# A change to a kernel

A Trainium2 kernel in Tile. Each change is traced through the code before it is run; then its result is given, and at the end why.

## The inputs

The reference program's inputs, by name, type and shape:

~~~text
x: float32 [4, 192, 128, 128]
L0_conv_w_qkv: float32 [768, 192, 1, 1]
L0_conv_w_dw: float32 [768, 1, 3, 3]
L0_conv_w_proj: float32 [192, 192, 1, 1]
L0_conv_w_fc1: float32 [12, 192, 1, 1]
L0_conv_b_fc1: float32 [12]
L0_conv_w_fc2: float32 [192, 12, 1, 1]
L0_conv_b_fc2: float32 [192]
L0_conv_temperature: float32 [8, 1, 1]
L1_conv_pos_w: float32 [192, 1, 3, 3]
L1_conv_pos_b: float32 [192]
L1_conv_qkv_w: float32 [576, 192]
L1_conv_proj_w: float32 [192, 192]
~~~

## The kernel

This version passes the check below.

~~~python
from contextlib import ExitStack
import concourse.bass as bass
import concourse.tile as tile
from concourse import mybir
from concourse._compat import with_exitstack
F32 = mybir.dt.float32
BF16 = mybir.dt.bfloat16
AF = mybir.ActivationFunctionType
ALU = mybir.AluOpType
AX = mybir.AxisListType
B, C, H, W = 4, 192, 128, 128
HEADS0 = 8
CH0 = C // HEADS0
RED = 12
NPX = H * W
HALF = 96
G = 64
NG = 3
RB = 4
NB = H // RB
PX = RB * W
RING = 12
RING_K, RING_V = 16, 20
NT = 9
HD1 = 32
NS = NG * NT * 4
GT = NT * 4
QR = 28
def segments(row, n=RB):
    out, done = [], 0
    while done < n:
        slot = (row + done) % RING
        length = min(n - done, RING - slot)
        out.append((slot, length, done))
        done += length
    return out
def dwconv_taps(nc, out, ring, w, row, start):
    slot = row % RING
    start(out, ring[:, slot : slot + RB, 1 : W + 1])
    for t in range(NT):
        if t == 4:
            continue
        dy, dx = t // 3 - 1, t % 3
        for slot, n, o in segments(row + dy):
            nc.vector.scalar_tensor_tensor(
                out[:, o : o + n, :],
                ring[:, slot : slot + n, dx : dx + W],
                w[:, t : t + 1],
                out[:, o : o + n, :],
                ALU.mult,
                ALU.add,
            )
def rows3(t):
    return t.rearrange("p (r w) -> p r w", w=W)
@with_exitstack
def channel_attention_then_dilated_attention(ctx: ExitStack, tc: tile.TileContext, d, out: bass.AP):
    nc = tc.nc
    x = d["x"]
    const = ctx.enter_context(tc.tile_pool(name="const", bufs=1))
    dram = ctx.enter_context(tc.tile_pool(name="dram", bufs=1, space=bass.MemoryType.DRAM))
    def load(pool, name):
        t = pool.tile(list(d[name].shape), d[name].dtype, tag=name, name=name)
        nc.sync.dma_start(t, d[name])
        return t
    wp1 = load(const, "wp1")
    mix1, mix2, biases = [], [], []
    for b in range(B):
        mix1.append(const.tile([128, C], F32, tag=f"mix1{b}", name=f"mix1{b}"))
        mix2.append(const.tile([128, C], F32, tag=f"mix2{b}", name=f"mix2{b}"))
        nc.sync.dma_start(mix2[b][0:G], d["wp2"])
    for p in range(B // 2):
        biases.append(const.tile([128, NG], F32, tag=f"bias{p}", name=f"bias{p}"))
    qk_dram = dram.tile([B, 2 * C, H, W], F32, tag="qk_dram", name="qk_dram")
    v_dram = dram.tile([B, C, H, W], F32, tag="v_dram", name="v_dram")
    mix_dram = dram.tile([B, C, C], F32, tag="mix_dram", name="mix_dram")
    project(tc, d, x, load, qk_dram, v_dram, biases)
    channel_attention(tc, d, load, qk_dram, mix_dram, mix1, mix2)
    second_pass(tc, d, x, load, wp1, mix1, mix2, biases, v_dram, out)
def project(tc, d, x, load, qk_dram, v_dram, biases):
    nc = tc.nc
    with ExitStack() as ctx:
        wts = ctx.enter_context(tc.tile_pool(name="p1w", bufs=1))
        rings = ctx.enter_context(tc.tile_pool(name="p1r", bufs=1))
        xs_p = ctx.enter_context(tc.tile_pool(name="p1x", bufs=4))
        u_p = ctx.enter_context(tc.tile_pool(name="p1u", bufs=4))
        v_p = ctx.enter_context(tc.tile_pool(name="p1v", bufs=6))
        junk_p = ctx.enter_context(tc.tile_pool(name="p1j", bufs=2))
        st = ctx.enter_context(tc.tile_pool(name="p1s", bufs=2))
        ps_u = ctx.enter_context(tc.tile_pool(name="p1pu", bufs=6, space=bass.MemoryType.PSUM))
        ps_g = ctx.enter_context(tc.tile_pool(name="p1pg", bufs=2, space=bass.MemoryType.PSUM))
        wx, wx2, dwv = load(wts, "wx"), load(wts, "wx2"), load(wts, "dwv")
        wl, wl2, dwl = load(wts, "wl"), load(wts, "wl2"), load(wts, "dwl")
        wprojI, wprojT = load(wts, "eye"), load(wts, "wprojT")
        fc1T, bfc1, fc2T, bfc2 = (load(wts, n) for n in ("fc1T", "bfc1", "fc2T", "bfc2"))
        nc.vector.tensor_add(wprojI, wprojI, wprojT)
        ring = rings.tile([128, 3, RING, W + 2], F32, tag="ring", name="ring")
        nc.gpsimd.memset(ring, 0.0)
        for p in range(B // 2):
            im0 = 2 * p
            xsum = st.tile([128, 3, NB], F32, tag="xsum", name=f"xsum{p}")
            xcol = st.tile([128, 3, 2, H], F32, tag="xcol", name=f"xcol{p}")
            xrow = st.tile([128, 3, 3], F32, tag="xrow", name=f"xrow{p}")
            nc.gpsimd.memset(xrow, 0.0)
            if p:
                nc.gpsimd.memset(ring[:, :, RING - 1, :], 0.0)
            for i in range(NB + 1):
                if i < NB:
                    rows = slice(i * RB, (i + 1) * RB)
                    xt = xs_p.tile([128, 3, PX], F32, tag="xt", name=f"xt{p}_{i}")
                    nc.sync.dma_start(
                        xt[:, 0:2, :], x[im0 : im0 + 2, 0:128, rows, :].rearrange("b c h w -> c b (h w)")
                    )
                    for im in range(2):
                        nc.sync.dma_start(
                            xt[im * G : (im + 1) * G, 2, :], x[im0 + im, 128:C, rows, :].rearrange("c h w -> c (h w)")
                        )
                    slot = i * RB % RING
                    us = [u_p.tile([128, 3, PX], F32, tag="us", name=f"us{p}_{i}_{im}") for im in range(2)]
                    for mt in range(3):
                        cols = slice(mt * 128, (mt + 1) * 128)
                        pus = [ps_u.tile([128, PX], F32, tag="pu", name=f"pu{p}_{i}_{mt}_{im}") for im in range(2)]
                        for im in range(2):
                            nc.tensor.matmul(pus[im], wx[:, cols], xt[:, im, :], start=True, stop=False)
                        for im in range(2):
                            half = slice(im * G, (im + 1) * G)
                            nc.tensor.matmul(pus[im], wx2[half, cols], xt[half, 2, :], start=False, stop=True)
                        for im in range(2):
                            nc.scalar.copy(us[im][:, mt, :], pus[im])
                    for im in range(2):
                        nc.sync.dma_start(
                            qk_dram[im0 + im, :, rows, :].rearrange("(m c) h w -> c m (h w)", c=128), us[im]
                        )
                    pus = [ps_u.tile([128, PX], F32, tag="pu", name=f"pv{p}_{i}_{im}") for im in range(3)]
                    for im in range(2):
                        nc.tensor.matmul(pus[im], wx[:, 2 * C : 2 * C + 128], xt[:, im, :], start=True, stop=False)
                    for im in range(2):
                        half = slice(im * G, (im + 1) * G)
                        nc.tensor.matmul(
                            pus[im], wx2[half, 2 * C : 2 * C + 128], xt[half, 2, :], start=False, stop=True
                        )
                    for im in range(2):
                        half = slice(im * G, (im + 1) * G)
                        nc.tensor.matmul(pus[2][half], wx[:, 2 * C + 128 :], xt[:, im, :], start=True, stop=False)
                    for im in range(2):
                        half = slice(im * G, (im + 1) * G)
                        nc.tensor.matmul(
                            pus[2][half], wx2[half, 2 * C + 128 :], xt[half, 2, :], start=False, stop=True
                        )
                    for k in range(3):
                        nc.scalar.copy(ring[:, k, slot : slot + RB, 1 : W + 1], rows3(pus[k]))
                    for k in range(3):
                        junk = junk_p.tile([128, PX], F32, tag="junk", name=f"jx{p}_{i}_{k}")
                        nc.scalar.activation(junk, xt[:, k, :], AF.Copy, accum_out=xsum[:, k, i : i + 1])
                        nc.gpsimd.tensor_copy(
                            xcol[:, k, :, rows].rearrange("p c r -> p r c"), rows3(xt[:, k, :])[:, :, 0 : W : W - 1]
                        )
                    if i == 0:
                        nc.vector.tensor_reduce(xrow[:, :, 2:3], xt[:, :, 0:W], AX.X, ALU.add)
                    if i == NB - 1:
                        nc.vector.tensor_reduce(xrow[:, :, 0:1], xt[:, :, PX - W : PX], AX.X, ALU.add)
                if i == 0:
                    continue
                j = i - 1
                if i == NB:
                    nc.gpsimd.memset(ring[:, :, H % RING, :], 0.0)
                vts = v_p.tile([128, 3, PX], F32, tag="vts", bufs=3, name=f"v{p}_{j}")
                for k in range(3):
                    dwconv_taps(
                        nc,
                        rows3(vts[:, k, :]),
                        ring[:, k],
                        dwv[:, k, :],
                        j * RB,
                        lambda o, a, k=k: nc.scalar.activation(o, a, AF.Copy, scale=dwv[:, k, 4:5]),
                    )
                rows = slice(j * RB, (j + 1) * RB)
                nc.sync.dma_start(
                    v_dram[im0 : im0 + 2, 0:128, rows, :].rearrange("b c h w -> c b (h w)"), vts[:, 0:2, :]
                )
                for im in range(2):
                    nc.sync.dma_start(
                        v_dram[im0 + im, 128:C, rows, :].rearrange("c h w -> c (h w)"), vts[im * G : (im + 1) * G, 2, :]
                    )
            gate_bias(nc, st, ps_g, p, xsum, xcol, xrow, wl, wl2, dwl, fc1T, bfc1, fc2T, bfc2, wprojI, biases[p])
def gate_bias(nc, st, ps_g, p, xsum, xcol, xrow, wl, wl2, dwl, fc1T, bfc1, fc2T, bfc2, wprojI, bias):
    small = lambda shape, name: st.tile(shape, F32, tag=name, name=f"{name}{p}")
    tot = small([128, 3], "tot")
    nc.vector.reduce_sum(tot, xsum, axis=AX.X)
    col = small([128, 3, 2], "col")
    nc.vector.reduce_sum(col, xcol, axis=AX.X)
    reach = small([128, 3, 3, 3], "reach")
    cut = small([128, 3, 3, 2], "cut")
    nc.vector.tensor_sub(reach[:, :, :, 1], tot.unsqueeze(2).to_broadcast([128, 3, 3]), xrow)
    for e, c in enumerate((1, 0)):
        nc.vector.tensor_copy(cut[:, :, :, e], col[:, :, c : c + 1].to_broadcast([128, 3, 3]))
        nc.vector.tensor_sub(cut[:, :, 0, e], cut[:, :, 0, e], xcol[:, :, c, H - 1])
        nc.vector.tensor_sub(cut[:, :, 2, e], cut[:, :, 2, e], xcol[:, :, c, 0])
        nc.vector.tensor_sub(reach[:, :, :, 2 * e], reach[:, :, :, 1], cut[:, :, :, e])
    taps = lambda a: a.rearrange("p y x -> p (y x)")
    lt = small([HALF, 2, 2, NT], "lt")
    for im in range(2):
        half = slice(im * G, (im + 1) * G)
        pl = ps_g.tile([HALF, 2, NT], F32, tag="pg", name=f"pl{p}_{im}")
        for m in range(2):
            cols = slice(m * HALF, (m + 1) * HALF)
            nc.tensor.matmul(pl[:, m, :], wl[:, cols], taps(reach[:, im]), start=True, stop=False)
            nc.tensor.matmul(pl[:, m, :], wl2[half, cols], taps(reach[half, 2]), start=False, stop=True)
        nc.vector.tensor_mul(lt[:, :, im, :], pl, dwl)
    pool = small([HALF, 2, 2], "pool")
    nc.vector.reduce_sum(pool, lt, axis=AX.X)
    nc.vector.tensor_scalar_mul(pool, pool, 1.0 / NPX)
    pf = ps_g.tile([RED, 2], F32, tag="pg", name=f"pf{p}")
    for s in range(2):
        nc.tensor.matmul(pf, fc1T[:, s, :], pool[:, s, :], start=s == 0, stop=s == 1)
    hid = small([RED, 2], "hid")
    nc.vector.tensor_scalar(hid, pf, bfc1, 0.0, ALU.add, ALU.max)
    pf2 = ps_g.tile([HALF, 2, 2], F32, tag="pg", name=f"pf2{p}")
    for m in range(2):
        nc.tensor.matmul(pf2[:, m, :], fc2T[:, m * HALF : (m + 1) * HALF], hid, start=True, stop=True)
    gate, sig = small([HALF, 2, 2], "gate"), small([HALF, 2, 2], "sig")
    nc.vector.tensor_add(gate, pf2, bfc2.unsqueeze(2).to_broadcast([HALF, 2, 2]))
    nc.scalar.activation(sig, gate, AF.Sigmoid)
    nc.vector.tensor_mul(gate, gate, sig)
    pb = ps_g.tile([128, NG], F32, tag="pg", name=f"pb{p}")
    for im in range(2):
        half = slice(im * G, (im + 1) * G)
        for to, cols in ((pb[:, im : im + 1], slice(0, 128)), (pb[half, 2:3], slice(128, C))):
            for s in range(2):
                nc.tensor.matmul(to, wprojI[:, s, cols], gate[:, s, im : im + 1], start=s == 0, stop=s == 1)
    nc.vector.tensor_copy(bias, pb)
def channel_attention(tc, d, load, qk_dram, mix_dram, mix1, mix2):
    nc = tc.nc
    with ExitStack() as ctx:
        wts = ctx.enter_context(tc.tile_pool(name="paw", bufs=1))
        band_p = ctx.enter_context(tc.tile_pool(name="pab", bufs=4))
        u_p = ctx.enter_context(tc.tile_pool(name="pau", bufs=3))
        q_p = ctx.enter_context(tc.tile_pool(name="paq", bufs=1))
        k_p = ctx.enter_context(tc.tile_pool(name="pak", bufs=1))
        st = ctx.enter_context(tc.tile_pool(name="pas", bufs=2))
        fin = ctx.enter_context(tc.tile_pool(name="paf", bufs=1))
        ps_c = ctx.enter_context(tc.tile_pool(name="papc", bufs=4, space=bass.MemoryType.PSUM))
        ps_g = ctx.enter_context(tc.tile_pool(name="papg", bufs=2, space=bass.MemoryType.PSUM))
        ps_s = ctx.enter_context(tc.tile_pool(name="paps", bufs=2, space=bass.MemoryType.PSUM))
        same, fold, ones = load(wts, "same"), load(wts, "fold"), load(wts, "ones")
        wph, tempr = load(wts, "wph"), load(wts, "temp")
        logits = fin.tile([CH0, B, HEADS0, CH0], F32, tag="logits", name="logits")
        nq = fin.tile([CH0, B, HEADS0], F32, tag="nq", name="nq")
        nk = fin.tile([CH0, B, HEADS0, CH0], F32, tag="nk", name="nk")
        def convolved(hd, which, pool):
            c0 = which * C + hd * CH0
            full = pool.tile([128, B, W, CH0], F32, tag="conv", name=f"conv{which}_{hd}")
            stats = st.tile([128, B, CH0, 6], F32, tag=f"stats{which}", name=f"stats{which}_{hd}")
            for c4 in range(0, CH0, 4):
                band = band_p.tile([128, 4, 3, 128], F32, tag="band", name=f"band{which}_{hd}_{c4}")
                nc.sync.dma_start(band, d["bands"][:, c0 + c4 : c0 + c4 + 4])
                u = u_p.tile([128, 4, B, W], F32, tag="u", name=f"u{which}_{hd}_{c4}")
                for b in range(B):
                    nc.sync.dma_start(
                        u[:, :, b, :], qk_dram[b, c0 + c4 : c0 + c4 + 4].rearrange("c h w -> h c w")
                    )
                for c in range(4):
                    pc = ps_c.tile([128, B, W], F32, tag="pc", name=f"pc{which}_{hd}_{c4}_{c}")
                    nc.tensor.matmul(pc, band[:, c, 1, :], u[:, c], start=True, stop=False)
                    nc.tensor.matmul(
                        pc[:, :, 1:W], band[:, c, 0, :], u[:, c, :, 0 : W - 1], start=False, stop=False
                    )
                    nc.tensor.matmul(
                        pc[:, :, 0 : W - 1], band[:, c, 2, :], u[:, c, :, 1:W], start=False, stop=True
                    )
                    nc.scalar.copy(full[:, :, :, c4 + c], pc)
                    for b in range(B):
                        nc.vector.bn_stats(stats[:, b, c4 + c, :], pc[:, b, :])
            flat = stats.rearrange("p b c s -> p (b c) s")
            sq = st.tile([128, B, CH0], F32, tag=f"sq{which}", name=f"sq{which}_{hd}")
            sqf = sq.rearrange("p b c -> p (b c)")
            nc.vector.tensor_mul(flat[:, :, 1:5:3], flat[:, :, 1:5:3], flat[:, :, 1:5:3])
            nc.vector.tensor_add(sqf, flat[:, :, 1], flat[:, :, 4])
            nc.vector.tensor_scalar_mul(sqf, sqf, float(W // 2))
            nc.vector.tensor_add(sqf, sqf, flat[:, :, 2])
            nc.vector.tensor_add(sqf, sqf, flat[:, :, 5])
            return full, sq
        def products(hd, q, sq, k, sk):
            gram = ps_g.tile([HALF, B, HALF], F32, tag="gram", name=f"gram{hd}")
            for b in range(B):
                for w in range(0, W, 4):
                    four = lambda a: a[:, b, w : w + 4, :].rearrange("p w c -> p (w c)")
                    nc.tensor.matmul(gram[:, b, :], four(q), four(k), start=w == 0, stop=w + 4 == W)
            kept = st.tile([HALF, B, CH0, 4], F32, tag="kept", name=f"kept{hd}")
            nc.vector.tensor_mul(
                kept,
                gram.rearrange("p b (w c) -> p b c w", w=4),
                same.unsqueeze(1).unsqueeze(1).to_broadcast([HALF, B, CH0, 4]),
            )
            part = st.tile([HALF, B * CH0], F32, tag="part", name=f"part{hd}")
            nc.vector.reduce_sum(part, kept.rearrange("p b c w -> p (b c) w"), axis=AX.X)
            sm = ps_s.tile([CH0, 2 * B * CH0 + B], F32, tag="sm", name=f"sm{hd}")
            nc.tensor.matmul(sm[:, : B * CH0], fold, part, start=True, stop=True)
            nc.tensor.matmul(
                sm[:, B * CH0 : 2 * B * CH0], ones[:, :CH0], sk.rearrange("p b c -> p (b c)"), start=True, stop=True
            )
            for b in range(B):
                nc.tensor.matmul(
                    sm[:, 2 * B * CH0 + b : 2 * B * CH0 + b + 1], sq[:, b, :], ones[:, :1], start=True, stop=True
                )
            by_image = lambda a: a.rearrange("p (b c) -> p b c", b=B)
            nc.vector.tensor_copy(logits[:, :, hd, :], by_image(sm[:, : B * CH0]))
            nc.vector.tensor_copy(nk[:, :, hd, :], by_image(sm[:, B * CH0 : 2 * B * CH0]))
            nc.vector.tensor_copy(nq[:, :, hd], sm[:, 2 * B * CH0 :])
        for hd in range(HEADS0):
            q, sq = convolved(hd, 0, q_p)
            k, sk = convolved(hd, 1, k_p)
            products(hd, q, sq, k, sk)
        for n in (nq, nk):
            flat = n.rearrange("p b h -> p (b h)") if n is nq else n.rearrange("p b h c -> p (b h c)")
            nc.scalar.activation(flat, flat, AF.Sqrt)
            nc.vector.tensor_scalar_max(flat, flat, 1e-12)
            nc.vector.reciprocal(flat, flat)
        nc.vector.tensor_mul(nq, nq, tempr.unsqueeze(1).to_broadcast([CH0, B, HEADS0]))
        nh = B * HEADS0
        rows = logits.rearrange("p b h c -> p (b h) c")
        wide = lambda a: a.unsqueeze(2).to_broadcast([CH0, nh, CH0])
        nc.vector.tensor_mul(rows, rows, nk.rearrange("p b h c -> p (b h) c"))
        nc.vector.tensor_mul(rows, rows, wide(nq.rearrange("p b h -> p (b h)")))
        top, tot = fin.tile([CH0, nh], F32, tag="top", name="top"), fin.tile([CH0, nh], F32, tag="tot", name="tot")
        nc.vector.tensor_reduce(top, rows, AX.X, ALU.max)
        nc.vector.tensor_sub(rows, rows, wide(top))
        nc.scalar.activation(rows, rows, AF.Exp)
        nc.vector.reduce_sum(tot, rows, axis=AX.X)
        nc.vector.reciprocal(tot, tot)
        nc.vector.tensor_mul(rows, rows, wide(tot))
        for b in range(B):
            mixed = fin.tile([CH0, HEADS0, C], F32, tag="mixed", bufs=2, name=f"mixed{b}")
            for hd in range(0, HEADS0, 2):
                pm = ps_c.tile([128, B, W], F32, tag="pc", name=f"pm{b}_{hd}")
                two = pm.rearrange("p b w -> p (b w)")[:CH0, : 2 * C].rearrange("p (h o) -> p h o", h=2)
                for e in range(2):
                    nc.tensor.matmul(two[:, e, :], logits[:, b, hd + e, :], wph[:, hd + e, :], start=True, stop=True)
                nc.vector.tensor_copy(mixed[:, hd : hd + 2, :], two)
            nc.sync.dma_start(mix_dram[b].rearrange("(h c) o -> c h o", c=CH0), mixed)
            nc.sync.dma_start(mix1[b], mix_dram[b, 0:128, :])
            nc.sync.dma_start(mix2[b][G:128], mix_dram[b, 128:C, :])
def second_pass(tc, d, x, load, wp1, mix1, mix2, biases, v_dram, out):
    nc = tc.nc
    with ExitStack() as ctx:
        pool = lambda name, bufs, **kw: ctx.enter_context(tc.tile_pool(name=name, bufs=bufs, **kw))
        wts, rings = pool("p2w", 1), pool("p2r", 1)
        in_p, y_p, w7, w5, w4, w2, w1 = (
            pool(f"p2{c}", n) for c, n in (("x", 2), ("y", 4), ("c", 7), ("a", 5), ("b", 4), ("d", 2), ("e", 1))
        )
        psum = lambda name, bufs: pool(name, bufs, space=bass.MemoryType.PSUM)
        ps_c, ps_e, ps_q, ps_y, ps_s, ps_t = (
            psum(f"p2p{c}", n) for c, n in (("c", 2), ("e", 2), ("q", 1), ("y", 1), ("s", 1), ("t", 1))
        )
        wq1, wq2, wo, posw, posb = (load(wts, n) for n in ("wq1", "wq2", "wo", "posw", "posb"))
        pick, order, spread, ident16 = (load(wts, n) for n in ("pick", "order", "spread", "ident16"))
        nc.vector.tensor_scalar_add(posw[:, :, 4], posw[:, :, 4], 1.0)
        hring = rings.tile([128, 3, RING, W + 2], F32, tag="hring", name="hring")
        kring = rings.tile([128, NG, RING_K, W + 6], F32, tag="kring", name="kring")
        vring = rings.tile([128, NG, RING_V, W + 6], F32, tag="vring", name="vring")
        nc.gpsimd.memset(hring, 0.0)
        mm = nc.tensor.matmul
        work, tiles = [], {}
        halves2 = [slice(0, G), slice(G, 128)]
        def at(t, f, *args):
            work.append((t, len(work), f, args))
        def runs(n, dy, size, reflect):
            p, i = divmod(n, NB)
            out = []
            for o in range(RB):
                r = i * RB + o + dy
                if not 0 <= r < H:
                    if not reflect:
                        continue
                    r = -r if r < 0 else 2 * (H - 1) - r
                slot = (p * H + r) % size
                if out and out[-1][0] + out[-1][1] == slot and out[-1][2] + out[-1][1] == o:
                    out[-1][1] += 1
                else:
                    out.append([slot, 1, o])
            return out
        def loads(n):
            p, i = divmod(n, NB)
            rows = slice(i * RB, (i + 1) * RB)
            t = tiles["in", n] = in_p.tile([128, 6, PX], F32, tag="in", name=f"in{n}")
            for e, of in enumerate((x, v_dram)):
                of = of[2 * p : 2 * p + 2, :, rows, :]
                nc.sync.dma_start(t[:, 2 * e : 2 * e + 2, :], of[:, 0:128].rearrange("b c h w -> c b (h w)"))
                nc.sync.dma_start(t[halves2[e], 4:6, :], of[:, 128:C].rearrange("b c h w -> c b (h w)"))
        def plan_h(n):
            p, i = divmod(n, NB)
            slot = n * RB % RING
            def product(m, j):
                if j == 0:
                    tiles["ph", n, m] = ps_c.tile([128, PX], F32, tag="pc", name=f"ph{n}_{m}")
                ps, t = tiles["ph", n, m], tiles["in", n]
                for im in range(2):
                    if m < 2 and m != im:
                        continue
                    w = (wp1, mix1[2 * p + im], mix2[2 * p + im])[j]
                    to, cols = (ps, slice(0, 128)) if m < 2 else (ps[halves2[im]], slice(128, C))
                    mm(to, w[:, cols], t[:, 2 * j + im, :], start=j == 0, stop=j == 2)
                if j == 2:
                    nc.scalar.activation(
                        hring[:, m, slot : slot + RB, 1 : W + 1],
                        rows3(tiles.pop(("ph", n, m))),
                        AF.Identity,
                        bias=biases[p][:, m : m + 1],
                    )
            for m in range(3):
                for j in range(3):
                    at(n + 0.6 + 0.4 * (3 * m + j) / 9, product, m, j)
        def plan_conv(n):
            slot = n * RB % RING
            def centre(k):
                if k == 0:
                    tiles["y", n] = y_p.tile([128, 3, PX], F32, tag="y", name=f"y{n}")
                acc = tiles["pa", n, k] = ps_y.tile([128, PX], F32, tag="pa", name=f"pa{n}_{k}")
                nc.scalar.activation(
                    rows3(acc),
                    hring[:, k, slot : slot + RB, 1 : W + 1],
                    AF.Identity,
                    bias=posb[:, k : k + 1],
                    scale=posw[:, k, 4:5],
                )
            def tap(k, t, last):
                acc = rows3(tiles["pa", n, k])
                to = rows3(tiles["y", n][:, k, :]) if last else acc
                for slot, length, o in runs(n, t // 3 - 1, RING, False):
                    nc.vector.scalar_tensor_tensor(
                        to[:, o : o + length, :],
                        hring[:, k, slot : slot + length, t % 3 : t % 3 + W],
                        posw[:, k, t : t + 1],
                        acc[:, o : o + length, :],
                        ALU.mult,
                        ALU.add,
                    )
            for k in range(3):
                at(n + 2 + (8 * k + 0.2) / 24, centre, k)
                for j, t in enumerate((0, 1, 2, 6, 7, 8, 3, 5)):
                    at(n + 2 + (8 * k + j + 0.9) / 24, tap, k, t, j == 7)
        def project(to, n, col, j):
            y = tiles["y", n]
            for im in range(2):
                half = halves2[im]
                if j == 0:
                    mm(to[half], wq1[:, col : col + G], y[:, im, :], start=True, stop=False)
                else:
                    mm(to[half], wq2[half, col : col + G], y[half, 2, :], start=False, stop=True)
        def plan_kv(n):
            def product(which, g, j):
                if j == 0:
                    tiles["pkv", n, which, g] = ps_c.tile([128, PX], F32, tag="pc", name=f"pkv{n}_{which}_{g}")
                ps = tiles["pkv", n, which, g]
                project(ps, n, which * C + g * G, j)
                if j == 0:
                    return
                del tiles["pkv", n, which, g]
                ring, size = (kring, RING_K) if which == 1 else (vring, RING_V)
                slot, pad = n * RB % size, g + 1
                rows = ring[:, g, slot : slot + RB, :]
                nc.scalar.copy(rows[:, :, 3 : 3 + W], rows3(ps))
                nc.gpsimd.tensor_copy(rows[:, :, 3 - pad : 3], rows[:, :, 3 + pad : 3 : -1])
                nc.gpsimd.tensor_copy(rows[:, :, 3 + W : 3 + W + pad], rows[:, :, W + 1 : W + 1 - pad : -1])
            for which in (1, 2):
                for g in range(NG):
                    for j in range(2):
                        at(n + 3 + 0.42 * (6 * (which - 1) + 2 * g + j) / 12, product, which, g, j)
        def windows(ring, size, n, g, t):
            dil = g + 1
            dy, dx = (t // 3 - 1) * dil, (t % 3 - 1) * dil
            for slot, length, o in runs(n, dy, size, True):
                yield ring[:, g, slot : slot + length, 3 + dx : 3 + dx + W], slice(o * W, (o + length) * W)
        def plan_scores(n):
            t0 = n + 4.65
            def query(g):
                q = tiles["q", n, g] = ps_q.tile([128, PX], F32, tag="q", name=f"q{n}_{g}")
                for j in range(2):
                    project(q, n, g * G, j)
            def prod(g, t):
                q = tiles["q", n, g]
                to = tiles["prod", n, g, t] = w7.tile([128, PX], F32, tag="prod", name=f"prod{n}_{g}_{t}")
                for win, px in windows(kring, RING_K, n, g, t):
                    nc.vector.tensor_mul(rows3(to[:, px]), rows3(q[:, px]), win)
            def pick_sums(row):
                if row == 0:
                    tiles["sc", n] = ps_s.tile([128, PX], F32, tag="sc", name=f"sc{n}")
                for k in range(4 * row, min(4 * row + 4, NG * NT)):
                    quad = k % 4
                    mm(
                        tiles["sc", n][quad * 32 : (quad + 1) * 32, :],
                        pick[:, QR - 4 * row : QR - 4 * row + 32],
                        tiles.pop(("prod", n, *divmod(k, NT))),
                        start=row == 0,
                        stop=k + 4 >= NG * NT,
                    )
            for g in range(NG):
                at(t0 + (NT * g + 0.1) / 27, query, g)
                for t in range(NT):
                    at(t0 + (NT * g + t + 0.5) / 27, prod, g, t)
            for row in range(7):
                at(t0 + min(4 * row + 4.8, 28.0) / 27, pick_sums, row)
        def plan_softmax(n):
            t0 = n + 5.65
            nh = RB * NG
            by_tap = lambda a: a.rearrange("p r (g t f) -> p (r g) t f", t=NT, f=4)
            over = lambda a: a.rearrange("p r (g t f) -> p (r g) f t", t=NT, f=4)
            wide = lambda a: a.unsqueeze(2).to_broadcast([128, nh, NT, 4])
            whole = lambda a: a.rearrange("p r (g c) -> p (r g) c", c=GT)
            part = lambda s: tiles["parts", n][:, :, :, s, :].rearrange("p r g c -> p (r g) c")
            def reorder():
                s_sb = w1.tile([128, PX], F32, tag="s_sb", name=f"s{n}")
                nc.scalar.copy(s_sb, tiles.pop(("sc", n)))
                st = tiles["st", n] = ps_t.tile([128, RB, NS], F32, tag="st", name=f"st{n}")
                for r in range(RB):
                    mm(st[:, r, :], s_sb[:, r * W : (r + 1) * W], order, start=True, stop=True)
            def top():
                mx = tiles["mx", n] = w2.tile([128, nh, 4], F32, tag="mx", name=f"mx{n}")
                nc.vector.tensor_reduce(mx, over(tiles["st", n]), AX.X, ALU.max)
            def below():
                e = tiles["e", n] = w2.tile([128, RB, NS], F32, tag="e", name=f"e{n}")
                nc.vector.tensor_sub(by_tap(e), by_tap(tiles.pop(("st", n))), wide(tiles.pop(("mx", n))))
                nc.scalar.activation(e, e, AF.Exp, scale=HD1**-0.5)
            def total():
                sm = tiles["sm", n] = w2.tile([128, nh, 4], F32, tag="sm", name=f"sm{n}")
                nc.vector.reduce_sum(sm, over(tiles["e", n]), axis=AX.X)
                nc.vector.reciprocal(sm, sm)
            def divide():
                e = tiles["e", n]
                nc.gpsimd.tensor_mul(by_tap(e), by_tap(e), wide(tiles.pop(("sm", n))))
            def part0():
                tiles["parts", n] = w2.tile([128, RB, NG, 3, GT], BF16, tag="parts", name=f"parts{n}")
                nc.scalar.copy(part(0), whole(tiles["e", n]))
            def rest():
                e = whole(tiles["e", n])
                nc.gpsimd.tensor_sub(e, e, part(0))
            def part1():
                nc.scalar.copy(part(1), whole(tiles["e", n]))
            def part2():
                nc.gpsimd.tensor_sub(part(2), whole(tiles.pop(("e", n))), part(1))
            def transposed(g):
                parts = tiles["parts", n]
                pe = ps_t.tile([128, RB, NS], F32, tag="st", name=f"pe{n}_{g}").bitcast(BF16)
                pe = pe.rearrange("p r c -> p (r c)")[:NS, :PX]
                for r in range(RB):
                    nc.tensor.transpose(
                        pe[:, r * W : (r + 1) * W], parts[:, r, g].rearrange("p s c -> p (s c)"), ident16
                    )
                e_sb = tiles["e_sb", n, g] = w2.tile([NS, PX], BF16, tag=f"e_sb{g}", name=f"e_sb{n}_{g}")
                nc.scalar.copy(e_sb, pe)
            for t, f in (
                (0.045, reorder),
                (0.07, top),
                (0.09, below),
                (0.14, total),
                (0.16, divide),
                (0.19, part0),
                (0.21, rest),
                (0.24, part1),
                (0.26, part2),
            ):
                at(t0 + t, f)
            for g in range(NG):
                at(t0 + 0.31 + 0.04 * g, transposed, g)
        def plan_mixed(n):
            p, i = divmod(n, NB)
            t0 = n + 6.1
            def expand(g, t):
                ex = tiles["ex", n, g, t] = ps_e.tile([128, PX], F32, tag="ex", name=f"ex{n}_{g}_{t}")
                mm(ex, spread[:, t, :], tiles["e_sb", n, g], start=True, stop=True)
            def term(g, t):
                ex = tiles.pop(("ex", n, g, t))
                if t == 0:
                    to = tiles["acc", n, g] = w5.tile([128, PX], F32, tag="acc", name=f"acc{n}_{g}")
                else:
                    to = w4.tile([128, PX], F32, tag="term", name=f"term{n}_{g}_{t}")
                for win, px in windows(vring, RING_V, n, g, t):
                    nc.vector.tensor_mul(rows3(to[:, px]), rows3(ex[:, px]), win)
                if t:
                    acc = tiles["acc", n, g]
                    nc.gpsimd.tensor_add(acc, acc, to)
            def outputs(m, g):
                if m == 0 and g == 0:
                    tiles["o", n] = w2.tile([128, 3, PX], F32, tag="o", name=f"o{n}")
                if g == 0:
                    tiles["po", n, m] = [
                        ps_c.tile([128, PX], F32, tag="pc", name=f"po{n}_{m}_{e}") for e in range(2 - m)
                    ]
                ps, acc, o = tiles["po", n, m], tiles["acc", n, g], tiles["o", n]
                for im in range(2):
                    half = halves2[im]
                    to, cols = (ps[0][half], slice(128, C)) if m else (ps[im], slice(0, 128))
                    mm(to, wo[half, g, cols], acc[half], start=g == 0, stop=g == NG - 1)
                if g < NG - 1:
                    return
                rows = slice(i * RB, (i + 1) * RB)
                for e in range(2 - m):
                    nc.scalar.copy(o[:, 2 * m + e, :], ps[e])
                if m == 0:
                    nc.sync.dma_start(
                        out[2 * p : 2 * p + 2, 0:128, rows, :].rearrange("b c h w -> c b (h w)"), o[:, 0:2, :]
                    )
                    return
                for im in range(2):
                    nc.sync.dma_start(
                        out[2 * p + im, 128:C, rows, :].rearrange("c h w -> c (h w)"), o[halves2[im], 2, :]
                    )
            for g in range(NG):
                for t in range(NT):
                    at(t0 + (NT * g + t - 0.6) / 27, expand, g, t)
                    at(t0 + (NT * g + t + 0.7) / 27, term, g, t)
            for m in range(2):
                for g in range(NG):
                    at(n + 7.42 + 0.03 * (3 * m + g), outputs, m, g)
        for n in range(2 * NB):
            at(n - 0.5, loads, n)
            for plan in (plan_h, plan_conv, plan_kv, plan_scores, plan_softmax, plan_mixed):
                plan(n)
        with tc.manual_schedule():
            for _, _, f, args in sorted(work, key=lambda w: w[:2]):
                f(*args)
def _shapes_only():
    import numpy as np
    f = np.float32
    eye = np.eye(C, dtype=f).reshape(2, HALF, C).transpose(1, 0, 2)
    pick = np.zeros((128, QR + 32), f)
    pick[np.arange(128), QR + np.arange(128) // HD1] = 1
    order = np.zeros((128, NS), f)
    for col in range(NS):
        order[col // 4 % 4 * 32 + col // 16 * 4 + col % 4, col] = 1
    spread = np.zeros((3, NT, 4, NT, 4, HD1), f)
    for t in range(NT):
        for h in range(4):
            spread[:, t, h, t, h] = 1
    import ml_dtypes
    bf = ml_dtypes.bfloat16
    return {
        "same": np.repeat(np.eye(4, dtype=f), CH0, axis=0),
        "fold": np.tile(np.eye(CH0, dtype=f), (4, 1)),
        "ones": np.ones((128, CH0), f),
        "eye": eye,
        "pick": pick,
        "order": order,
        "spread": spread.reshape(NS, NT, 128).astype(bf),
        "ident16": np.eye(128, dtype=f).astype(bf),
    }
def _laid_out(inputs):
    import numpy as np
    a = {k: np.asarray(v) for k, v in inputs.items()}
    wq = a["L0_conv_w_qkv"][:, :, 0, 0]
    dw = a["L0_conv_w_dw"][:, 0].reshape(4 * C, NT)
    wproj = a["L0_conv_w_proj"][:, :, 0, 0]
    w1 = a["L1_conv_qkv_w"]
    def halves(w):
        return w.reshape(2, HALF, -1).transpose(1, 0, 2)
    def twice(w):
        g = w.reshape(NG, G, -1).transpose(1, 0, 2)
        return np.concatenate([g, g])
    def rest(w):
        return np.concatenate([w[128:], w[128:]])
    def by_tile(w):
        return np.stack([w[:128], w[:128], rest(w)], axis=1)
    bands = np.zeros((H, 2 * C, 3, H), dw.dtype)
    taps = dw[: 2 * C].reshape(2 * C, 3, 3)
    for dy in range(3):
        o = np.arange(max(0, 1 - dy), min(H, H + 1 - dy))
        bands[o + dy - 1, :, :, o] = taps[:, dy, :]
    wx = wq[: 3 * C].T
    out = {
        "x": a["x"],
        "wx": wx[:128],
        "wx2": rest(wx),
        "bands": bands,
        "wl": wq[3 * C :].T[:128],
        "wl2": rest(wq[3 * C :].T),
        "dwl": halves(dw[3 * C :]),
        "wprojT": halves(wproj.T),
        "fc1T": halves(a["L0_conv_w_fc1"][:, :, 0, 0].T),
        "bfc1": a["L0_conv_b_fc1"].reshape(RED, 1),
        "fc2T": a["L0_conv_w_fc2"][:, :, 0, 0].T,
        "bfc2": a["L0_conv_b_fc2"].reshape(2, HALF).T,
        "temp": np.broadcast_to(a["L0_conv_temperature"].reshape(1, HEADS0), (CH0, HEADS0)),
        "wph": wproj.T.reshape(HEADS0, CH0, C).transpose(1, 0, 2),
        "dwv": by_tile(dw[2 * C : 3 * C]),
        "wp1": wproj.T[:128],
        "wp2": wproj.T[128:],
        "posw": by_tile(a["L1_conv_pos_w"].reshape(C, NT)),
        "posb": by_tile(a["L1_conv_pos_b"].reshape(C, 1))[:, :, 0],
        "wq1": w1.T[:128],
        "wq2": rest(w1.T),
        "wo": twice(a["L1_conv_proj_w"].T),
        **_shapes_only(),
    }
    return {k: np.ascontiguousarray(v) for k, v in out.items()}
def build(arrays):
    import concourse.bacc as bacc
    nc = bacc.Bacc("TRN2", target_bir_lowering=False, num_devices=1)
    d = {
        n: nc.dram_tensor(f"in_{n}", a.shape, mybir.dt.from_np(a.dtype), kind="ExternalInput").ap()
        for n, a in arrays.items()
    }
    out = nc.dram_tensor("out_0", (B, C, H, W), F32, kind="ExternalOutput").ap()
    with tile.TileContext(nc) as tc:
        channel_attention_then_dilated_attention(tc, d, out)
    return nc
def kernel(**inputs):
    from concourse.bass_utils import run_bass_kernel_spmd
    arrays = _laid_out(inputs)
    nc = build(arrays)
    r = run_bass_kernel_spmd(nc, [{f"in_{n}": v for n, v in arrays.items()}], core_ids=[0])
    return r.results[0]["out_0"]
~~~

## The check

Each version is built for the chip and then run in the instruction-level simulator with its race detector on. The run must end, and the outputs must be finite and agree with the reference within bounds. A version can fail by a data race, a semaphore race, a deadlock, NaN or inf, wrong values, a read of memory that it has not written, or a refusal by the build. The simulator fills memory that was never written with NaN and refuses most reads of bytes that still belong to an earlier tile. Tile gives a tile its slot at its first write; tiles of one tag take their slots in the order in which the code first writes them, while other ready work may be reordered; a deadlock over slots is found when the kernel is built. The race detector takes semaphore waits and drains, with what follows from them, as order. Queue order serves between TensorE's matmuls and transposes, except in the row-tile case below; on another engine it does not order a compute instruction's write after an earlier compute instruction's read, whatever the distance. It also counts as data races, when nothing orders them, two engines on one PSUM bank and 32-partition quadrant, reads included; two matmuls from different row tiles of one tiling mode into one bank and quadrant; and two Pool instructions in which different Q7 cores both read or both write the same 16 partitions, the cores being counted from each operand's start partition. A wait on an engine's compute instruction covers its earlier compute instructions. Most reads of SBUF or PSUM bytes last written under another tensor's name are refused, padding included.

## Change 1, to the kernel above

~~~diff
--- before.py
+++ after.py
@@ -70,7 +70,7 @@
         nc.sync.dma_start(mix2[b][0:G], d["wp2"])
     for p in range(B // 2):
         biases.append(const.tile([128, NG], F32, tag=f"bias{p}", name=f"bias{p}"))
-    qk_dram = dram.tile([B, 2 * C, H, W], F32, tag="qk_dram", name="qk_dram")
+    qk_dram = dram.tile([2 * C, H, B, W], F32, tag="qk_dram", name="qk_dram")
     v_dram = dram.tile([B, C, H, W], F32, tag="v_dram", name="v_dram")
     mix_dram = dram.tile([B, C, C], F32, tag="mix_dram", name="mix_dram")
     project(tc, d, x, load, qk_dram, v_dram, biases)
@@ -82,7 +82,7 @@
         wts = ctx.enter_context(tc.tile_pool(name="p1w", bufs=1))
         rings = ctx.enter_context(tc.tile_pool(name="p1r", bufs=1))
         xs_p = ctx.enter_context(tc.tile_pool(name="p1x", bufs=4))
-        u_p = ctx.enter_context(tc.tile_pool(name="p1u", bufs=4))
+        u_p = ctx.enter_context(tc.tile_pool(name="p1u", bufs=2))
         v_p = ctx.enter_context(tc.tile_pool(name="p1v", bufs=6))
         junk_p = ctx.enter_context(tc.tile_pool(name="p1j", bufs=2))
         st = ctx.enter_context(tc.tile_pool(name="p1s", bufs=2))
@@ -115,7 +115,7 @@
                             xt[im * G : (im + 1) * G, 2, :], x[im0 + im, 128:C, rows, :].rearrange("c h w -> c (h w)")
                         )
                     slot = i * RB % RING
-                    us = [u_p.tile([128, 3, PX], F32, tag="us", name=f"us{p}_{i}_{im}") for im in range(2)]
+                    us = u_p.tile([128, 3, RB, 2, W], F32, tag="us", name=f"us{p}_{i}")
                     for mt in range(3):
                         cols = slice(mt * 128, (mt + 1) * 128)
                         pus = [ps_u.tile([128, PX], F32, tag="pu", name=f"pu{p}_{i}_{mt}_{im}") for im in range(2)]
@@ -125,10 +125,10 @@
                             half = slice(im * G, (im + 1) * G)
                             nc.tensor.matmul(pus[im], wx2[half, cols], xt[half, 2, :], start=False, stop=True)
                         for im in range(2):
-                            nc.scalar.copy(us[im][:, mt, :], pus[im])
-                    for im in range(2):
+                            nc.scalar.copy(us[:, mt, :, im, :], rows3(pus[im]))
                         nc.sync.dma_start(
-                            qk_dram[im0 + im, :, rows, :].rearrange("(m c) h w -> c m (h w)", c=128), us[im]
+                            qk_dram[cols, rows, im0 : im0 + 2, :].rearrange("c h b w -> c h (b w)"),
+                            us[:, mt].rearrange("p h b w -> p h (b w)"),
                         )
                     pus = [ps_u.tile([128, PX], F32, tag="pu", name=f"pv{p}_{i}_{im}") for im in range(3)]
                     for im in range(2):
@@ -232,8 +232,8 @@
     nc = tc.nc
     with ExitStack() as ctx:
         wts = ctx.enter_context(tc.tile_pool(name="paw", bufs=1))
-        band_p = ctx.enter_context(tc.tile_pool(name="pab", bufs=4))
-        u_p = ctx.enter_context(tc.tile_pool(name="pau", bufs=3))
+        band_p = ctx.enter_context(tc.tile_pool(name="pab", bufs=3))
+        u_p = ctx.enter_context(tc.tile_pool(name="pau", bufs=2))
         q_p = ctx.enter_context(tc.tile_pool(name="paq", bufs=1))
         k_p = ctx.enter_context(tc.tile_pool(name="pak", bufs=1))
         st = ctx.enter_context(tc.tile_pool(name="pas", bufs=2))
@@ -250,26 +250,46 @@
             c0 = which * C + hd * CH0
             full = pool.tile([128, B, W, CH0], F32, tag="conv", name=f"conv{which}_{hd}")
             stats = st.tile([128, B, CH0, 6], F32, tag=f"stats{which}", name=f"stats{which}_{hd}")
-            for c4 in range(0, CH0, 4):
-                band = band_p.tile([128, 4, 3, 128], F32, tag="band", name=f"band{which}_{hd}_{c4}")
-                nc.sync.dma_start(band, d["bands"][:, c0 + c4 : c0 + c4 + 4])
-                u = u_p.tile([128, 4, B, W], F32, tag="u", name=f"u{which}_{hd}_{c4}")
-                for b in range(B):
-                    nc.sync.dma_start(
-                        u[:, :, b, :], qk_dram[b, c0 + c4 : c0 + c4 + 4].rearrange("c h w -> h c w")
-                    )
-                for c in range(4):
-                    pc = ps_c.tile([128, B, W], F32, tag="pc", name=f"pc{which}_{hd}_{c4}_{c}")
-                    nc.tensor.matmul(pc, band[:, c, 1, :], u[:, c], start=True, stop=False)
-                    nc.tensor.matmul(
-                        pc[:, :, 1:W], band[:, c, 0, :], u[:, c, :, 0 : W - 1], start=False, stop=False
-                    )
-                    nc.tensor.matmul(
-                        pc[:, :, 0 : W - 1], band[:, c, 2, :], u[:, c, :, 1:W], start=False, stop=True
-                    )
-                    nc.scalar.copy(full[:, :, :, c4 + c], pc)
-                    for b in range(B):
-                        nc.vector.bn_stats(stats[:, b, c4 + c, :], pc[:, b, :])
+            for e0 in range(0, CH0 // 2, 3):
+                band = band_p.tile([128, 2, 3, 3, 3, 32], F32, tag="band", name=f"band{which}_{hd}_{e0}")
+                u = u_p.tile([128, 2, 3, 2, B * W], F32, tag="u", name=f"u{which}_{hd}_{e0}")
+                if not (which or hd or e0 > 3):
+                    nc.gpsimd.memset(u, 0.0)
+                for e in range(2):
+                    first = c0 + e * (CH0 // 2) + e0
+                    for r in range(2):
+                        nc.sync.dma_start(
+                            band[r * G : r * G + 34, e].rearrange("p c v x o -> p c (v x o)"),
+                            d["bands"][:, first : first + 3, :],
+                        )
+                    for j in range(4):
+                        top, end = max(0, 32 * j - 1), min(H, 32 * j + 33)
+                        at = (j + e) % 2 * G + top - (32 * j - 1)
+                        nc.sync.dma_start(
+                            u[at : at + end - top, e, :, j // 2, :],
+                            qk_dram[first : first + 3, top:end].rearrange("c h b w -> h c (b w)"),
+                        )
+                for c in range(3):
+                    pcs = [
+                        ps_c.tile([128, B, W], F32, tag="pc", name=f"pc{which}_{hd}_{e0}_{c}_{e}") for e in range(2)
+                    ]
+                    for dx in (1, 0, 2):
+                        to, of = slice(max(0, 1 - dx), min(W, W + 1 - dx)), slice(max(0, dx - 1), min(W, W + dx - 1))
+                        for j in range(4):
+                            for e in range(2):
+                                half = slice((j + e) % 2 * G, (j + e) % 2 * G + 34)
+                                nc.tensor.matmul(
+                                    pcs[e][32 * j : 32 * j + 32, :, to],
+                                    band[half, e, c, (0, 1, 1, 2)[j], dx, :],
+                                    u[half, e, c, j // 2, :].rearrange("p (b w) -> p b w", w=W)[:, :, of],
+                                    start=dx == 1,
+                                    stop=dx == 2,
+                                )
+                    for e in range(2):
+                        ch = e * (CH0 // 2) + e0 + c
+                        nc.scalar.copy(full[:, :, :, ch], pcs[e])
+                        for b in range(B):
+                            nc.vector.bn_stats(stats[:, b, ch, :], pcs[e][:, b, :])
             flat = stats.rearrange("p b c s -> p (b c) s")
             sq = st.tile([128, B, CH0], F32, tag=f"sq{which}", name=f"sq{which}_{hd}")
             sqf = sq.rearrange("p b c -> p (b c)")
@@ -329,7 +349,7 @@
         nc.vector.reciprocal(tot, tot)
         nc.vector.tensor_mul(rows, rows, wide(tot))
         for b in range(B):
-            mixed = fin.tile([CH0, HEADS0, C], F32, tag="mixed", bufs=2, name=f"mixed{b}")
+            mixed = fin.tile([CH0, HEADS0, C], F32, tag="mixed", name=f"mixed{b}")
             for hd in range(0, HEADS0, 2):
                 pm = ps_c.tile([128, B, W], F32, tag="pc", name=f"pm{b}_{hd}")
                 two = pm.rearrange("p b w -> p (b w)")[:CH0, : 2 * C].rearrange("p (h o) -> p h o", h=2)
@@ -659,11 +679,14 @@
         return np.concatenate([w[128:], w[128:]])
     def by_tile(w):
         return np.stack([w[:128], w[:128], rest(w)], axis=1)
-    bands = np.zeros((H, 2 * C, 3, H), dw.dtype)
+    bands = np.zeros((34, 2 * C, 3, 3, 32), dw.dtype)
     taps = dw[: 2 * C].reshape(2 * C, 3, 3)
+    o = np.arange(32)
     for dy in range(3):
-        o = np.arange(max(0, 1 - dy), min(H, H + 1 - dy))
-        bands[o + dy - 1, :, :, o] = taps[:, dy, :]
+        bands[o + dy, :, :, :, o] = taps[:, None, dy, :]
+    bands[0, :, 0] = 0
+    bands[33, :, 2] = 0
+    bands = bands.reshape(34, 2 * C, 288)
     wx = wq[: 3 * C].T
     out = {
         "x": a["x"],
~~~

### Trace

1. Hunks in order.
- `qk_dram` becomes `[2 * C, H, B, W]`.
- `p1u` goes from 4 bufs to 2; `us` is now one `[128, 3, RB, 2, W]` tile per strip.
- Copies go to `us[:, mt, :, im, :]`, with one DMA to `qk_dram` per `mt`.
- `pab` goes from 4 bufs to 3, `pau` from 3 to 2.
- `convolved` is rewritten: `band` is `[128, 2, 3, 3, 3, 32]`, `u` is `[128, 2, 3, 2, 512]`. A conditional memset of `u`, 34-row operands at partition 0 or 64, and 32-partition outputs in two `pc` banks are new.
- `mixed` drops to one buffer.
- Host `bands` becomes `[34, 384, 288]`.

2. Does the new write of `qk_dram` match its layout? With `mt`=1, `i`=5, `p`=1: `cols` 128..255, `rows` 20..23, images 2..3. The source `us[:, mt]` is [128, 4, 2, 128], viewed as [128, 4, 256]. The destination is [128, 4, 2, 128], where b steps W and w steps 1, so `(b w)` merges to 256 contiguous. The copy into `us[:, mt, :, im, :]` is [128, 4, 128], the same as `rows3(pus[im])`. Three `mt` and both `im` are written before the DMA that reads them, and three DMAs of 128 channels cover all 384. One `us` tile is 3·4·2·128·4 = 12288 bytes, and two make 24576, the same as the old four of 6144. This closes.

3. Does `channel_attention` still fit? Bytes per partition:
- `band` 2·3·288·4 = 6912, times 3 = 20736; `u` 2·3·2·512·4 = 24576, times 2 = 49152.
- `conv` 49152, two pools = 98304.
- `stats` 2304, two tags, two bufs = 9216; `sq` 1536; `kept` 3072; `part` 768.
- `fin`: 3072 + 128 + 3072 + 128 + 128 + 6144 = 12672.
- Weights: 16 + 96 + 96 + 6144 + 32 = 6384.
- `const`: 768 + 6144 + 24 = 6936.

The total is 208776. The Trainium skill's SBUF page gives about 208 KiB usable, so about 4,000 bytes remain. Rounding of the small tiles takes some tens of bytes each, which does not use that up.

4. Are the band values right? `bands[o + dy, ..., o]` puts output row o of a block at input rows o..o+2, row 0 being the row above the block. Variant 0 has its row 0 zeroed, variant 2 its row 33. The matmul chooses `(0, 1, 1, 2)[j]`, so the top block ignores row 0 and the bottom block row 33. `taps[:, None, dy, :]` gives [384, 1, 3(dx)], broadcast over the variants. The last axes (v, dx, o) flatten to 288, matching `"p c v x o -> p c (v x o)"`. For `dx`=0, `to` is 1..W and `of` is 0..W-1, as in the old left tap; `dx`=2 mirrors it. The arithmetic holds.

5. Do the matmuls collide in PSUM? Operands of 34 rows start at 0 or 64, which makes two row tiles. For `pcs[0]`, j=0..3 use halves 0, 1, 0, 1 and quadrants 0..3; for `pcs[1]`, halves 1, 0, 1, 0. Each (bank, quadrant) pair therefore sees one half only, for all three `dx`. Two row tiles do write one bank, but in different quadrants, and the check counts bank and quadrant together. In each quadrant `start` is on `dx`=1, which covers all W columns and clears that quadrant only, as the skill's PSUM page says for the zero region. The partial-width taps then add. Output is 4·128 = 512 fp32 columns, one bank. Four `pc` bufs hold two pairs, and ScalarE and VectorE read each bank under Tile's dependencies. No conflict follows.

6. Does every matmul read only bytes written under its own `u`? The read is `u[half, e, c, j // 2, :]`, always 34 rows. Writes by `at` and `top:end`, with e=0:
- j=0: `top`=0, `end`=33, `at` = 0 + 0 + 1 = 1; rows 1..33 are written in plane 0.
- j=1: `top`=31, `end`=65, `at`=64; rows 64..97, plane 0.
- j=2: `top`=63, `end`=97, `at`=0; rows 0..33, plane 1.
- j=3: `top`=95, `end`=128, `at`=64; rows 64..96, plane 1.

Thus partition 0 of plane 0 and partition 97 of plane 1 get no DMA. For e=1 the halves swap: partition 64 of plane 0 and partition 33 of plane 1 get none. The matmul with j=0 reads partition 0 of plane 0 anyway, because `half` is 0..33.

7. Does the memset supply those rows? It is guarded by `if not (which or hd or e0 > 3)`. `CH0 // 2` is 12, so `e0` runs 0, 3, 6, 9. The memset runs for `u0_0_0` and `u0_0_3` only, which fill the two slots of `pau`. Those two tiles are complete: zeros, then DMAs.

8. The third tile, `u0_0_6`, is a new `u_p.tile` of the same tag and takes a slot first used by `u0_0_0`. Its writers are the eight DMAs of step 6 alone. Could the leftover zeros be accepted? Their values would be harmless, since the band row is zero too. But the bytes at partition 0, plane 0 were last written under `u0_0_0`, and the check refuses most reads of bytes last written under another tensor's name, padding included. The first matmul for `e0`=6, c=0, dx=1, j=0, e=0 names rows 0..33 of plane 0 and so includes partition 0. Nothing between allocation and that matmul writes it, on any schedule. All later tiles, `e0`=9 and every other head, have the same gap.

9. Is `band` complete? For r=0 and r=1, rows 0..33 and 64..97 of both e are written in full per tile, by four DMAs; the matmul reads exactly those rows. Partitions 34..63 and 98..127 of `u` and `band` are never read. This one is clean.

10. `mixed` with one buffer only makes the next image's writes follow the previous DMA read. The `full` and `stats` writes cover channels e·12 + e0 + c, each of 0..23 once.

11. Weighing: space, shapes, PSUM placement and band values stand. The fault met on every schedule is the edge-row read of the third `u` tile, whose zeros belong to an earlier tile. It stops the run before any value is compared, so the forecast is a refused read.

Verdict before the run: it reads memory that it has not written, or goes out of bounds (chance of passing: 5 in 100).

### Result

The version read memory that it had not written, or went out of bounds.

~~~text
RuntimeError: Attempt to read data for sbuf tensor u0_0_6_6439 (id: 453) accessed memory that's potentially conflicting with
  - u0_0_0_6193 (line 255, id: 449)
~~~

## Trying a fix

Step 8 found this fault: the message's `u0_0_6` is the third `u` tile, and the conflicting `u0_0_0` is the earlier owner of its slot. The guard on the memset set it off. A repair must write the edge rows under each tile's own name, so the memset becomes unconditional.

~~~diff
--- before.py
+++ after.py
@@ -254,6 +254,5 @@
                 band = band_p.tile([128, 2, 3, 3, 3, 32], F32, tag="band", name=f"band{which}_{hd}_{e0}")
                 u = u_p.tile([128, 2, 3, 2, B * W], F32, tag="u", name=f"u{which}_{hd}_{e0}")
-                if not (which or hd or e0 > 3):
-                    nc.gpsimd.memset(u, 0.0)
+                nc.gpsimd.memset(u, 0.0)
                 for e in range(2):
                     first = c0 + e * (CH0 // 2) + e0
~~~

Every one of the 64 `u` tiles is now zeroed under its own name before its eight DMAs, so all 34 rows of each operand are written. Each memset starts at partition 0, so the Q7 cores are counted alike, and Tile makes it wait for the slot's last matmuls and the DMAs wait for it. No space is added. The remaining risk is a fault hidden behind the refused read, such as a race between row tiles or a wrong band value, which steps 4 and 5 argue against. Chance of passing: 86 in 100.

The patched version passed the check.

The run confirms that clearing each `u` under its own name ends the refused read; no chip ran the patched version. The patch ends the refusal, but by the code it only quiets the check: a chip would have found zeros in those rows already. It clears whole tiles, although of the rows that the matmuls read only the four edge rows lack a write. Each tile's eight DMAs now follow a memset that waits for the slot's last reads, giving up the change's clear-once scheme. Writing the rows under each new tile's name is not the only repair, as "must" in the text above the patch has it: two fixed tiles with tags of their own, cleared once and used in turn, would keep the rows' owner. Clearing only the edge rows of each tile before its DMAs would be another mend. The latter was not run.

## Why change 1 failed

The deciding rule is the check's: most reads of bytes last written under another tensor's name are refused, padding included, so for these matmuls zeros do not pass from one tile of a tag to the next in its slot. Before the change the four DMAs into `u` filled all 128 partitions, and every row the matmul read was the tile's own.

A chip would likely be unharmed (not run). By the code the leftover bytes are zeros in both slots, since every tile skips the same rows, and `bands[0, :, 0] = 0` and `bands[33, :, 2] = 0` zero their weights. The memset per tile gives the rows the owner that the checker wants.

The trace in hindsight. Step 8 decided it, on the unwritten rows found in step 6 and the guard in step 7, and it predicted the pair of tiles in the message. The space doubt in step 3 is settled: its 208776 bytes recount correctly, and the simulator ran. The PSUM placement in step 5 recounts correctly, and the patched version passed with those matmul lines unchanged. Step 8's remark that the leftover values "would be harmless" agrees with the code, though no run tested it.

To carry over. When border rows are cleared once and later loads skip them, check whether the later iterations use the same tile or a new tile of the same tag, and whether any read takes in the skipped rows.
